# A change to a kernel

A Trainium2 kernel in raw Bass. Each change is traced through the code before it is run; then its result is given, and at the end why.

## The inputs

From the reference program:

~~~python
kernel_name = 'mk_gnn_preln_d1_gnn_r8_af5081'
_drawn_inputs = setup_inputs
def setup_inputs(seed: int=0):
    np.random.seed(seed)
    _w = jnp.asarray
    def _rec_inputs():
        import jax
        import jax.numpy as jnp
        _gk = jax.random.key(seed)
        x = -0.000202 + 1 * jax.random.normal(jax.random.fold_in(_gk, 1), (12500, 128), jnp.float32)
        src = jax.random.randint(jax.random.fold_in(_gk, 2), (200000,), 0, 12500, jnp.int32)
        dst = jax.random.randint(jax.random.fold_in(_gk, 3), (200000,), 0, 12500, jnp.int32)
        _o = jnp.argsort(dst, stable=True)
        src = src[_o]
        dst = dst[_o]
        return (x, src, dst)
    x, src, dst = _rec_inputs()
    def _L0_gnn_setup():
        import jax, jax.numpy as jnp
        import numpy as np
        N, E, F, H, L = (6250, 75000, 128, 128, 5)
        key = jax.random.key(seed)
        ks = jax.random.split(key, 16)
        s = 1.0 / np.sqrt(H)
        u = lambda k, shape: jax.random.uniform(k, shape, jnp.float32, -s, s)
        return {'x': jax.random.normal(ks[0], (N, F), jnp.float32), 'edge_index': jax.random.randint(ks[1], (2, E), 0, N, jnp.int64), 'enc_w1': u(ks[2], (H, F)), 'enc_b1': u(ks[3], (H,)), 'enc_w2': u(ks[4], (H, H)), 'enc_b2': u(ks[5], (H,)), 'conv_w': u(ks[6], (L, H, H)), 'gru_wih': u(ks[7], (3 * H, H)), 'gru_whh': u(ks[8], (3 * H, H)), 'gru_bih': u(ks[9], (3 * H,)), 'gru_bhh': u(ks[10], (3 * H,)), 'dec_w1': u(ks[11], (H, H)), 'dec_b1': u(ks[12], (H,)), 'dec_w2': u(ks[13], (F, H)), 'dec_b2': u(ks[14], (F,))}
    _L0_gnn_all = _L0_gnn_setup()
    _L0_gnn_in = {k: v for k, v in _L0_gnn_all.items() if k in ('enc_w1', 'enc_b1', 'enc_w2', 'enc_b2', 'conv_w', 'gru_wih', 'gru_whh', 'gru_bih', 'gru_bhh', 'dec_w1', 'dec_b1', 'dec_w2', 'dec_b2')}
    del _L0_gnn_all
    return {'x': x, 'src': src, 'dst': dst, 'L0_gnn_enc_w1': _L0_gnn_in['enc_w1'], 'L0_gnn_enc_b1': _L0_gnn_in['enc_b1'], 'L0_gnn_enc_w2': _L0_gnn_in['enc_w2'], 'L0_gnn_enc_b2': _L0_gnn_in['enc_b2'], 'L0_gnn_conv_w': _L0_gnn_in['conv_w'], 'L0_gnn_gru_wih': _L0_gnn_in['gru_wih'], 'L0_gnn_gru_whh': _L0_gnn_in['gru_whh'], 'L0_gnn_gru_bih': _L0_gnn_in['gru_bih'], 'L0_gnn_gru_bhh': _L0_gnn_in['gru_bhh'], 'L0_gnn_dec_w1': _L0_gnn_in['dec_w1'], 'L0_gnn_dec_b1': _L0_gnn_in['dec_b1'], 'L0_gnn_dec_w2': _L0_gnn_in['dec_w2'], 'L0_gnn_dec_b2': _L0_gnn_in['dec_b2']}
def setup_inputs(seed=0):
    import zlib
    import numpy as np
    out = dict(_drawn_inputs(seed))
    spreads = {}
    factors = {'L0_gnn_enc_w1': 3.444,
     'L0_gnn_enc_b1': 5.835,
     'L0_gnn_enc_w2': 3.867,
     'L0_gnn_enc_b2': 9.198,
     'L0_gnn_conv_w': 4.2,
     'L0_gnn_gru_wih': 2.715,
     'L0_gnn_gru_whh': 21.298,
     'L0_gnn_gru_bih': 200.0,
     'L0_gnn_gru_bhh': 200.0,
     'L0_gnn_dec_b1': 8.0,
     'L0_gnn_dec_b2': 4.985}
    for name, (base, spread) in spreads.items():
        noise = np.random.default_rng([zlib.crc32(name.encode()), seed]).standard_normal(out[name].shape)
        drawn = base * np.exp(spread * noise) if base else spread * noise
        out[name] = jnp.asarray(drawn.astype(out[name].dtype))
    for name, factor in factors.items():
        out[name] = (out[name] * factor).astype(out[name].dtype)
    return out
~~~

## The kernel

This version passes the check below. Parts that the changes do not touch are left out, as marked.

~~~python
from contextlib import ExitStack
import concourse.bass as bass
from concourse import mybir
P = 128
F32 = mybir.dt.float32
F32R = mybir.dt.float32r
BF16 = mybir.dt.bfloat16
FP16 = mybir.dt.float16
U8 = mybir.dt.uint8
U16 = mybir.dt.uint16
I16 = mybir.dt.int16
I32 = mybir.dt.int32
ALU = mybir.AluOpType
ACT = mybir.ActivationFunctionType
AX_X = mybir.AxisListType.X
N_NODES = 12500
N_EDGES = 200000
LAYERS = 5
H = 128
EPS = 1e-5
X_PARTS = 4
CHUNK = 512
J = CHUNK // P
CHUNKS = -(-N_NODES // CHUNK)
LAST = CHUNKS - 1
LAST_J = -(-(N_NODES - LAST * CHUNK) // P)
NODES_PAD = LAST * CHUNK + LAST_J * P
BLOCKS = NODES_PAD // P
TILES = -(-N_EDGES // P)
GT = 8
GROUPS = -(-TILES // GT)
GROUP_NODES = NODES_PAD // GROUPS
TILE_NODES = GROUP_NODES // GT
MARGIN = 64
ROWS = P
WINDOW = GROUP_NODES + 2 * MARGIN
PLACE = 2 * H
OLD = WINDOW - GROUP_NODES
STEPS = CHUNK // GROUP_NODES
ITER_TILES = STEPS * GT
TAIL_GROUPS = GROUPS - LAST * STEPS
SLOTS = 4
TILE_COLS = CHUNKS * ITER_TILES
# ... lines 44 to 50 stand in the diff
STRIP_UNITS = PIECES * len(UNITS)
RING_UNITS = 2 * len(UNITS)
PORTIONS = PIECES // 2
PORTION = 2 * PIECE
AHEAD, FRONT, LIGHT = 6, 12, 7
FIRST_BUILT, FIRST_STRIP, FIRST_PORTION = 6, 9, 0
SUB = 4
SUBS = DENSE_CHUNKS * CHUNK // SUB
SET = 4
SET_PAIRS = SET // 2
PAIR_NODES = 2 * SUB
CHUNK_PAIRS = CHUNK // PAIR_NODES
CHUNK_SETS = CHUNK_PAIRS // SET_PAIRS
ALL_PAIRS = DENSE_CHUNKS * CHUNK_PAIRS
SETS = DENSE_CHUNKS * CHUNK_SETS
EIGHTH = 64
EIGHTHS = CHUNK // EIGHTH
HALF = EIGHTH // 2
EIGHTH_PAIRS = EIGHTH // PAIR_NODES
ALL_EIGHTHS = DENSE_CHUNKS * EIGHTHS
ROW = PIECE * EIGHTH
COUNT_BANKS = 3
G_LAST = 7
HOTS = 2
KEYS = BLOCKS * SUB
KEY_SETS = CHUNK // SUB
GRAIN = 16
WIN_ROWS = N_EDGES // GRAIN + 8
FIRST_COLS = -(-TILE_COLS // P)
KEY_BANKS = -(-2 * DENSE_CHUNKS * P // CHUNK)
def cuts(n, parts):
    return [(n * i + parts - 1) // parts for i in range(parts + 1)]
X_AT = cuts(LAST, X_PARTS)
assert GROUP_NODES * GROUPS == NODES_PAD and GROUPS % SLOTS == 0 and STEPS == 2 * SLOTS and TAIL_GROUPS == SLOTS
assert PLACE + WINDOW + ROWS // 2 <= CHUNK
assert MARGIN <= GROUP_NODES and TILE_NODES * GT == GROUP_NODES and FIRST_DENSE < DENSE_CHUNKS
assert PIECE * PIECES == BLOCKS and PIECES % 2 == 0 and KEYS <= CHUNK and KEYS < 2048
assert LAST % (2 * X_PARTS) == 0 and ALL_EIGHTHS % 2 == 0 and SET == 4
W_FOLD, W_HH, W_ENC1, W_ENC2, W_DEC1, W_DEC2 = 0, 3, 7, 8, 10, 11
W_CONV = (9, 6, 12, 13, 14)
W_BLOCKS = 15
W_LATER = 7
B_ENC1, B_ENC2, B_IH, B_HH, B_DEC1 = 0, 1, 2, 5, 8
B_COLS = 9
R, Z, N = 0, 1, 2
DUMP_ROWS = P
G_STEPS = 11
N_LOADS = 4
N_EDGE_LOADS = 4
N_CONSTS = 14
N_FLAGS = 5
def tiles_of(c, s):
    return min(GT, TILES - (c * STEPS + s) * GT) if isinstance(c, int) else GT
def in_turn(a, b):
    n = len(a) + len(b)
    both = [(len(a) and (2 * i + 1) * n / len(a), True, x) for i, x in enumerate(a)]
    both += [(len(b) and (2 * i + 1) * n / len(b), False, x) for i, x in enumerate(b)]
    return [(first, x) for _, first, x in sorted(both)]
def in_stages(*stages, between=None):
    for number in range(CHUNKS + len(stages) - 1):
        for s in reversed(range(len(stages))):
            chunk = number - s
            if stages[s] and 0 <= chunk <= LAST:
                stages[s](chunk, LAST_J if chunk == LAST else J)
        if between:
            between(number)
def wait(engine, semaphore, value):
    if not isinstance(value, int) or value > 0:
        engine.wait_ge(semaphore, value)
class Stage:
    def __init__(self, layer):
        self.layer = layer
        self.first = layer == 0
        self.dense = FIRST_DENSE if self.first else DENSE_CHUNKS
        self.c0 = self.dense
        self.gathered_chunks = LAST - self.dense
        self.steps = GROUPS - self.dense * STEPS
        self.n_pieces = self.dense * PIECES
        self.end = self.steps - LIGHT
        first, end = (self.c0 - 1, STEPS - 1), (LAST, TAIL_GROUPS - 1)
        self.groups = [divmod(g, STEPS) for g in range(first[0] * STEPS + first[1], end[0] * STEPS + end[1] + 1)]
        self.halves = 2 * (end[0] + 1) - (2 * first[0] + first[1] // SLOTS)
        self.staged = end[0] + 1 - first[0]
        self.moves = LAST - self.c0
        self.old_loads = (CHUNKS, 0) if self.first else (self.dense + 1, self.gathered_chunks)
        earlier = [Stage(n) for n in range(layer)]
        self.v = layer * CHUNKS
        self.group = sum(len(e.groups) for e in earlier) - (first[0] * STEPS + first[1])
        self.half = sum(e.halves for e in earlier) - (2 * first[0] + first[1] // SLOTS)
        self.iteration = sum(e.staged for e in earlier) - first[0]
        self.moved = sum(e.moves for e in earlier)
        self.move0 = self.moved - self.c0
        self.strips = sum(e.dense for e in earlier)
        self.old = [sum(e.old_loads[i] for e in earlier) for i in range(2)]
        self.tiles_before = [sum(tiles_of(c, s) for e in earlier for c, s in e.groups if s % SLOTS == slot) for slot in range(SLOTS)]
        self.spread_gru()
    def sets_to(self, step):
        if step < FIRST_BUILT:
            return -(-CHUNK_SETS * (step + 1) // FIRST_BUILT)
        return min(SETS, CHUNK_SETS - (CHUNK_SETS - SETS) * (step + 1 - FIRST_BUILT) // (self.end - FIRST_BUILT))
    def units_to(self, step):
        all_units = self.dense * STRIP_UNITS
        return max(0, min(all_units, -(-all_units * (step + 1 - FIRST_STRIP) // (self.end - FIRST_STRIP))))
    def widened_to(self, step):
        if step < FIRST_STRIP - 1:
            return 0
        return min(self.dense * STRIP_UNITS, self.units_to(step) + len(UNITS))
    def pieces_to(self, step):
        if step >= self.end:
            return self.n_pieces + (0 if self.layer == LAYERS - 1 else min(AHEAD, step + 1 - self.end))
        if self.first:
            return self.units_to(step) // len(UNITS)
        return FRONT - (FRONT - self.n_pieces) * (step + 1) // self.end
    def pieces_at(self, step):
        before = AHEAD if step < 0 else self.pieces_to(step - 1)
        return [divmod(m, PIECES) for m in range(before, self.pieces_to(step))]
    def strip_end(self, i):
        return next(t for t in range(-1, self.steps) if self.pieces_to(t) >= (i + 1) * PIECES)
    def spread_gru(self):
        ready = [(self.strip_end(i) + 2, i) for i in range(self.dense)]
        ready += [((d + 1) * STEPS + (2 if d < self.gathered_chunks - 1 else 1), self.dense + d) for d in range(self.gathered_chunks)]
        self.gru_at, at = {}, -3
        for step, chunk in sorted(ready) + [(self.steps, LAST)]:
            at = self.gru_at[chunk] = max(step, at + 3)
        self.order = sorted(self.gru_at, key=lambda chunk: self.gru_at[chunk])
        for i in range(self.dense - 1):
            assert self.gru_at[i] + 1 <= self.strip_end(i + 1)
        assert self.gru_at[LAST - 1] + 3 == self.gru_at[LAST] == self.steps
    def active(self, step):
        return [(chunk, step - self.gru_at[chunk] + 1) for chunk in self.order if 1 <= step - self.gru_at[chunk] + 1 <= G_LAST]
    def gathered(self, c, s):
        if not isinstance(c, int):
            at = self.c0 + 1
            return c * (2 * 16 * GT) + (self.gathered(at, s) - at * 2 * 16 * GT)
        slot = s % SLOTS
# ... lines 186 to 197 stand in the diff
        return (i + self.strips) * STRIP_UNITS + (p * len(UNITS) + u)
    def pieces_loaded(self, i, p):
        return (i + self.strips) * (16 * PIECES // 2) + 16 * (p // 2 + 1)
    def old_loaded(self, d, kind):
        return d * 16 + 16 * (self.old[kind] + 1)
def gnn(nc, x, src, dst, dst_next, firsts, group_firsts, dst_rows, windows, weights, biases, dec_b2, out):
    table = [nc.dram_tensor(f"table{i}", (NODES_PAD, 2 * H), F32, kind="Internal").ap() for i in range(2)]
    folded = nc.dram_tensor("folded", (LAYERS, P, 3 * H), F32, kind="Internal").ap()
    states = nc.dram_tensor("states", (CHUNKS, P, CHUNK), F32, kind="Internal").ap()
    adjacency = nc.dram_tensor("adjacency", (DENSE_CHUNKS, P, PIECES, EIGHTHS * ROW), U8, kind="Internal").ap()
    keys = nc.dram_tensor("keys", (P, 2 * SUBS), F32, kind="Internal").ap()
    sums = nc.dram_tensor("sums", (NODES_PAD + DUMP_ROWS, H), F32, kind="Internal").ap()
    def chunk_rows(rows, c, j):
        if j == J:
            return rows[0:LAST * CHUNK, :].rearrange("(c j p) f -> c p j f", p=P, j=J)[c, :, :, :]
        return rows[LAST * CHUNK:NODES_PAD, :].rearrange("(j p) f -> p j f", p=P)
    def by_tile(tile, j, f=H):
        return tile[:, 0:j * f].rearrange("p (j f) -> p j f", f=f)
    ctx = ExitStack()
    with ctx:
        def sb(name, shape, dt=F32):
            return ctx.enter_context(nc.sbuf_tensor(name, shape, dt))
        def ps(name):
            return ctx.enter_context(nc.psum_tensor(name, [P, CHUNK], F32))
        def sem(name):
            return ctx.enter_context(nc.semaphore(name))
        w = sb("w", [P, W_BLOCKS * H])
        b = sb("b", [P, B_COLS])
        b_rz = sb("b_rz", [P, 2])
        b2_all = sb("b2_all", [P, H])
        ones_all = sb("ones_all", [P, P])
        ones_bf = sb("ones_bf", [P, 1], BF16)
        identity = sb("identity", [P, P])
        src_all = sb("src_all", [P, TILE_COLS], I16)
        dst_rel = sb("dst_rel", [P, TILE_COLS], BF16)
        numbers = sb("numbers", [P, WINDOW], BF16)
        place_cols = sb("place_cols", [P, GROUP_COLS])
        flags = sb("flags", [P, N_FLAGS])
        n_outside = sb("n_outside", [1, 1], I32)
        src_stage = sb("src_stage", [P, ITER_TILES], I32)
        dst_stage = sb("dst_stage", [P, ITER_TILES])
        rows = sb("rows", [P, H])
        place = sb("place", [P, WINDOW])
        running = sb("running", [P, SUM_COLS])
        chunk_sum = sb("chunk_sum", [P, CHUNK])
        strip_sum = sb("strip_sum", [P, CHUNK])
        h_old = [sb("h_old0", [P, CHUNK]), sb("h_old1", [P, CHUNK])]
        gate_r = sb("gate_r", [P, CHUNK])
        gate_z = sb("gate_z", [P, CHUNK])
        gate_n = sb("gate_n", [P, CHUNK])
        diff = sb("diff", [P, CHUNK])
        h_new = sb("h_new", [P, CHUNK])
        pre_n = gate_r
        table_stage = sb("table_stage", [P, J * 2 * H])
        by_half = table_stage[:, :].bitcast(F32R).rearrange("p (j i f) -> p j i f", i=2, f=H)
        first_states = [h_new, chunk_sum]
        relu_h, decT = gate_n, diff
        out_stage = table_stage[:, 0:CHUNK]
        x_stage = table_stage[:, CHUNK:2 * CHUNK]
        x_norm, xT, encT = gate_r, gate_z, gate_n
        early_room = ExitStack()
        room = early_room.enter_context(nc.sbuf_tensor("room", [P, ROOM + HOT_ROOM], F32))
        early_room.close()
        parts = sb("parts", [P, BLOCKS, 2, H], F32R)
        counts = sb("counts", [P, 2, PIECE, CHUNK], F32R)
        raw = sb("raw", [P, 2, EIGHTHS, ROW], U8)
        messages = sb("messages", [P, SLOTS, GT, 2, H], F32R)
        selection = sb("selection", [P, 2, GT, ROWS], F32R)
        taken = [0]
        def carve(elements, dt=F32, size=4):
            at = taken[0]
            taken[0] += (elements * size + 3) // 4
            assert taken[0] <= ROOM
            piece = room[:, at:taken[0]]
            return piece if dt is F32 else piece.bitcast(dt)
        first_room = carve(NODES_PAD + DUMP_ROWS)
        x_rows = first_room[:, 0:NODES_PAD]
        zeros = first_room
        dst_f = carve(TILE_COLS)
        stats = carve(BLOCKS * 6).rearrange("p (k s) -> p k s", s=6)
# ... lines 278 to 420 left out
        parts_loaded = [sem(f"parts_loaded{i}") for i in range(PORTIONS)]
# ... lines 422 to 444 left out
        def choose(engine, general, first_layer, layers):
# ... lines 446 to 448 left out
            with engine.Else():
                first_layer(Stage(0))
                for layer in range(1, LAYERS):
                    layers(Stage(layer))
        @block.sync
        def _(sp):
# ... lines 455 to 457 left out
                a, e = X_AT[i] * J, (X_AT[i + 1] * J if i < X_PARTS - 1 else BLOCKS)
                sp.dma_start(x_rows[:, a * H:e * H].rearrange("p (k f) -> p k f", f=H),
                             x[a * P:e * P, :].rearrange("(k p) f -> p k f", p=P)).then_inc(x_loaded[i], 16)
            def turn(count):
                if not isinstance(count, int):
                    sp.sem_inc(turns[3], 1)
            def store_state(c, j, ready, count):
                sp.wait_ge(ready, count)
                turn(count)
                sp.dma_start(states[c, :, 0:j * P], h_new[:, 0:j * P]).then_inc(state_stored, 16)
            def store_table(t, u, c, j):
                sp.wait_ge(table_out, u + 1)
                turn(u)
                sp.dma_start(chunk_rows(table[t], c, j), by_tile(table_stage, j, 2 * H)).then_inc(table_stored, 16)
            def load_x(n, c, j):
                wait(sp, out_ready, n)
                turn(n)
                sp.dma_start(by_tile(x_stage, j), chunk_rows(x, c, j)).then_inc(x_again, 16)
            def store_out(n, c, j):
                sp.wait_ge(out_ready, n + 1)
                turn(n)
                sp.dma_start(chunk_rows(out, c, j), by_tile(out_stage, j)).then_inc(out_stored, 16)
            sp.wait_ge(fold_out, LAYERS)
            sp.dma_start(folded.rearrange("l p e -> p l e"), fold_stage).then_inc(fold_stored, 16)
            sp.wait_ge(fold_stored, 16)
            def load_fold(layer):
                if layer > 0:
                    sp.wait_ge(gates_ps, 4 * CHUNKS * layer)
                sp.dma_start(w[:, W_FOLD * H:(W_FOLD + 3) * H], folded[layer, :, :]).then_inc(fold_loaded, 16)
            load_fold(0)
            for c in range(CHUNKS):
                j = LAST_J if c == LAST else J
                sp.wait_ge(h0_ready, c + 1)
                sp.dma_start(states[c, :, 0:j * P], first_states[c % 2][:, 0:j * P]).then_inc(first_states_stored[c % 2], 16)
                sp.wait_ge(table_out, c + 1)
                sp.dma_start(chunk_rows(table[0], c, j), by_tile(first_stages[c % 2], j, 2 * H)).then_inc(first_tables_stored[c % 2], 16)
            for u in range(2):
                sp.wait_ge(first_states_stored[u], 16 * ((CHUNKS + 1 - u) // 2))
                sp.wait_ge(first_tables_stored[u], 16 * ((CHUNKS + 1 - u) // 2))
            sp.sem_inc(state_stored, 16 * CHUNKS)
            sp.sem_inc(table_stored, 16 * CHUNKS)
            def load_old(c, j, buffer, last_use):
                if last_use is not None:
                    sp.wait_ge(gru, 5 * last_use + 3)
                    turn(last_use)
                sp.dma_start(h_old[buffer][:, 0:j * P], states[c, :, 0:j * P]).then_inc(h_loaded[buffer], 16)
            def new_state(layer, v, n, c, j):
                if layer < LAYERS - 1:
                    store_state(c, j, gru, 5 * v + 5)
                else:
                    load_x(n, c, j)
            def new_table(layer, v, n, c, j):
                if layer < LAYERS - 1:
                    store_table((layer + 1) % 2, v + CHUNKS, c, j)
                else:
                    store_out(n, c, j)
            def store_eighth(e):
                sp.wait_ge(counts_out, (e + 1) * EIGHTH_PAIRS)
                c, q = divmod(e, EIGHTHS)
                sp.dma_start(adjacency[c, :, :, q * ROW:(q + 1) * ROW], eighth_rows[:, e % 2, :, :]).then_inc(counts_stored[e % 2], 16)
            def load_keys(c):
                wait(sp, hot, (c - 1) * CHUNK_SETS)
                sp.dma_start(chunk_keys[c % 2].rearrange("p (i s) -> p i s", i=2),
                             keys.rearrange("p (i c s) -> c p i s", i=2, s=KEY_SETS)[c, :, :, :]).then_inc(keys_loaded[c % 2], 16)
            def load_piece(k, i, p):
                wait(sp, expanded, (i + k.strips) * STRIP_UNITS + (p - 2) * len(UNITS) + len(UNITS))
                if k.first and p == 0:
                    for u in range(2):
                        sp.wait_ge(counts_stored[u], 16 * (i + 1) * EIGHTHS // 2)
                sp.dma_start(raw[:, p % 2, :, :].rearrange("p q e -> p (q e)"), adjacency[i, :, k.piece(i, p), :]).then_inc(raw_loaded[p % 2], 16)
            def load_portion(layer, portion, stored):
                sp.wait_ge(table_stored, 16 * (CHUNKS * layer + stored + 1))
                a = portion * PORTION
                sp.dma_start(parts[:, a:a + PORTION, :, :].rearrange("p k i f -> p k (i f)").bitcast(F32),
                             table[layer % 2][a * P:(a + PORTION) * P, :].rearrange("(k p) f -> p k f", p=P)).then_inc(parts_loaded[portion], 16)
            def last_chunk_of(portion):
                return min(LAST, ((portion + 1) * PORTION - 1) // J)
            def next_portion(k, portion):
                if k.layer < LAYERS - 1:
                    sp.wait_ge(unit_used, (k.strips + k.dense - 1) * STRIP_UNITS + (portion + 1) * 2 * len(UNITS))
# ... lines 538 to 550 stand in the diff
                    i, p = divmod(i * PIECES + p + 2, PIECES)
                    if i < k.dense:
                        load_piece(k, i, p)
                    else:
                        load_piece(following, i - k.dense, p)
                sp.wait_ge(state_stored, 16 * CHUNKS)
                sp.wait_ge(keys_out, KEY_BANKS)
                sp.dma_start(keys, edge_keys).then_inc(keys_stored, 16)
                sp.wait_ge(keys_stored, 16)
                load_keys(0)
                load_keys(1)
                sp.wait_ge(key_cols_there, 1)
                load_old(k.order[0], J, 0, None)
                def states_and_tables(step):
                    for chunk, t in k.active(step):
                        n, j = k.order.index(chunk), LAST_J if chunk == LAST else J
                        if t == 4:
                            if n + 1 < CHUNKS:
                                after = k.order[n + 1]
                                load_old(after, LAST_J if after == LAST else J, 0, n)
                            new_state(0, n, None, chunk, j)
                        if t == 5:
                            new_table(0, n, None, chunk, j)
                def after_unit(n):
                    n += len(UNITS)
                    if n < k.dense * STRIP_UNITS and n % len(UNITS) == len(UNITS) - 1:
                        load_after(*divmod(n // len(UNITS), PIECES))
                def after_set(m):
                    done = (m + 1) * SET_PAIRS
                    if done % EIGHTH_PAIRS == 0:
                        store_eighth(done // EIGHTH_PAIRS - 1)
                    if (m + 1) % CHUNK_SETS == 0 and 2 <= (m + 1) // CHUNK_SETS + 1 < DENSE_CHUNKS:
                        load_keys((m + 1) // CHUNK_SETS + 1)
                for step in range(k.steps):
                    work = in_turn(range(k.units_to(step - 1), k.units_to(step)), range(k.sets_to(step - 1), k.sets_to(step)))
                    if not work:
                        states_and_tables(step)
                    for at, (is_unit, n) in enumerate(work):
                        if at == min(2, len(work) - 1):
                            states_and_tables(step)
                        if is_unit:
                            after_unit(n)
                        else:
                            after_set(n)
                    if 0 <= step - FIRST_PORTION < PORTIONS:
                        load_portion(0, step - FIRST_PORTION, LAST)
                    if step == FIRST_STRIP - 1:
                        load_piece(k, 0, 0)
                        load_piece(k, 0, 1)
                        load_after(0, 0)
                    if step >= k.end:
                        for i, p in k.pieces_at(step):
                            load_after(i, p)
                    if step == k.end + 1:
                        sp.wait_ge(built, ALL_PAIRS)
                        sp.dma_start(w[:, W_DEC1 * H:(W_DEC2 + 1) * H], weights[:, W_DEC1 * H:(W_DEC2 + 1) * H]).then_inc(weights_again, 16)
                    next_portions(k, step)
                for step in range(k.steps, k.steps + G_LAST):
                    states_and_tables(step)
                load_fold(1)
                next_portion(k, PORTIONS - 1)
            def layers(k):
                layer, c0 = k.layer, k.c0
                last_layer = layer == LAYERS - 1
                following = None if last_layer else Stage(layer + 1)
                def load_after(i, p):
                    i, p = divmod(i * PIECES + p + 2, PIECES)
                    if i < DENSE_CHUNKS:
                        load_piece(k, i, p)
                    elif following:
                        load_piece(following, i - DENSE_CHUNKS, p)
                def states_and_tables(step):
                    for chunk, t in k.active(step):
                        v, n, j = k.v + k.order.index(chunk), k.order.index(chunk), LAST_J if chunk == LAST else J
                        if t == 4:
                            new_state(layer, v, n, chunk, j)
                            if chunk < DENSE_CHUNKS - 1:
                                load_old(chunk + 1, J, 0, v)
                            if chunk == DENSE_CHUNKS - 1:
                                load_old(LAST, LAST_J, 0, v)
# ... lines 631 to 647 left out
                next_portion(k, PORTIONS - 1)
# ... lines 649 to 747 left out
        def _(act):
# ... lines 749 to 866 left out
            def first_layer(k):
                following = Stage(1)
                def gru_steps(step, *now):
                    for chunk, t in k.active(step):
                        n, j = k.order.index(chunk), LAST_J if chunk == LAST else J
# ... lines 872 to 877 left out
                def unit_after(n):
# ... lines 879 to 882 left out
                    if n < k.dense * STRIP_UNITS:
                        i, m = divmod(n, STRIP_UNITS)
                        expand_unit(k, i, *divmod(m, len(UNITS)))
                for step in range(k.steps):
# ... lines 887 to 901 left out
                    if step >= k.end:
                        for i, p in k.pieces_at(step):
                            expand(following, i - k.dense, p)
                            if p == 0:
                                strip_done(k, k.dense - 1)
                for step in range(k.steps, k.steps + G_LAST):
                    gru_steps(step, 2, 3, 4)
            def layers(k):
                layer = k.layer
                following = None if layer == LAYERS - 1 else Stage(layer + 1)
# ... lines 912 to 918 left out
                def gru_steps(step):
                    active = k.active(step)
                    for chunk, t in active:
                        if t != 3:
                            chunk_step(layer, t, k.v + k.order.index(chunk), k.order.index(chunk), LAST_J if chunk == LAST else J)
                    for chunk, t in active:
                        if t == 3:
                            chunk_step(layer, t, k.v + k.order.index(chunk), k.order.index(chunk), LAST_J if chunk == LAST else J)
# ... lines 927 to 954 left out
        def _(dve):
# ... lines 956 to 1196 left out
            def first_layer(k):
                c0 = k.c0
                def gru_steps(step):
                    for chunk, t in k.active(step):
                        n, j = k.order.index(chunk), LAST_J if chunk == LAST else J
# ... lines 1202 to 1220 left out
                for step in range(k.steps):
# ... lines 1222 to 1233 left out
                    else:
                        add_previous(k, c, s, sum_used=k.order.index(c - 2) if c > c0 + 1 else None)
# ... lines 1236 to 1260 left out
            def layers(k):
                layer, c0 = k.layer, k.c0
                def gru_steps(step):
                    for chunk, t in k.active(step):
                        h = h_old[0 if chunk < DENSE_CHUNKS or chunk == LAST else 1]
                        chunk_step(layer, t, k.v + k.order.index(chunk), k.order.index(chunk), LAST_J if chunk == LAST else J, h)
# ... lines 1267 to 1272 left out
                for step in range(k.steps):
# ... lines 1274 to 1279 left out
                    else:
                        add_previous(k, c, s, sum_used=k.v + k.order.index(c - 2) if c > c0 + 1 else k.v - 1)
# ... lines 1282 to 1341 left out
        def _(pe):
# ... lines 1343 to 1484 left out
            def first_layer(k):
                c0 = k.c0
                following = Stage(1)
                def gru_steps(step, *now):
                    for chunk, t in k.active(step):
                        n, j = k.order.index(chunk), LAST_J if chunk == LAST else J
                        if chunk == LAST:
                            a, complete = running, (agg_added, 2 * (k.group + GROUPS))
                        elif chunk < k.dense:
# ... lines 1494 to 1503 left out
                for step in range(k.steps):
# ... lines 1505 to 1517 left out
                    if step >= k.end:
                        for i, p in k.pieces_at(step):
                            sum_piece(following, i - k.dense, p)
# ... lines 1521 to 1538 left out
            def layers(k):
                layer, c0 = k.layer, k.c0
                last_layer = layer == LAYERS - 1
                following = None if last_layer else Stage(layer + 1)
# ... lines 1543 to 1557 left out
                def gru_steps(step):
                    for chunk, t in k.active(step):
                        n = k.order.index(chunk)
# ... lines 1561 to 1613 left out
BUILD_ROOM = (PORTIONS - 2) * PORTION * 2 * H
# ... lines 1615 to 1658 left out
~~~

## The check

Each version is built for the chip and then run in the instruction-level simulator with its race detector on. The run must end, and the outputs must be finite and agree with the reference within bounds. A version can fail by a data race, a semaphore race, a deadlock, NaN or inf, wrong values, a read of memory that it has not written, or a refusal by the build. The simulator fills memory that was never written with NaN and refuses most reads of bytes that still belong to an earlier tile.

## Change 1, to the kernel above

~~~diff
--- before.py
+++ after.py
@@ -44,7 +44,7 @@
 GROUP_COLS = CHUNKS * STEPS
 SUM_COLS = CHUNK + MARGIN
 DENSE_CHUNKS = 13
-FIRST_DENSE = 10
+FIRST_DENSE = 11
 PIECE = 7
 PIECES = BLOCKS // PIECE
 UNITS = ((0, 4), (4, 7))
@@ -186,12 +186,12 @@
         return 16 * (self.tiles_before[slot] + sum(tiles_of(*g) for g in self.groups if g <= (c, s) and g[1] % SLOTS == slot))
     def number_of(self, chunk):
         return self.order.index(chunk)
-    def late_portion(self):
-        return (self.dense * J - 1) // PORTION
+    def late_portions(self):
+        return list(range((self.dense - 1) * J // PORTION, (self.dense * J - 1) // PORTION + 1))
     def piece(self, i, p):
         if not self.first and isinstance(i, int) and i == 0:
-            late = (Stage(self.layer - 1).late_portion(), PORTIONS - 1)
-            order = [portion for portion in range(PORTIONS) if portion not in late] + list(late)
+            late = Stage(self.layer - 1).late_portions() + [PORTIONS - 1]
+            order = [portion for portion in range(PORTIONS) if portion not in late] + late
             return 2 * order[p // 2] + p % 2
         return p
     def unit(self, i, p, u):
@@ -538,13 +538,14 @@
                     stored = max(k.number_of(c) for c in range(portion * PORTION // J, last_chunk_of(portion) + 1))
                     load_portion(k.layer + 1, portion, stored)
             def next_portions(k, step):
-                late = k.late_portion()
+                late = k.late_portions()
                 for portion in range(PORTIONS - 1):
                     used = (k.dense - 1) * PIECES + 2 * portion + 2
-                    if portion != late and k.pieces_to(step - 2) < used <= k.pieces_to(step - 1):
+                    if portion not in late and k.pieces_to(step - 2) < used <= k.pieces_to(step - 1):
                         next_portion(k, portion)
                 if step == k.gru_at[k.dense - 1] + 5:
-                    next_portion(k, late)
+                    for portion in late:
+                        next_portion(k, portion)
             def first_layer(k):
                 following = Stage(1)
                 def load_after(i, p):
~~~

### Trace

1. Hunks in order.
 - `FIRST_DENSE` 10 → 11: changes `Stage(0).dense`, `c0`, `steps`, `end`, `gru_at`, and the offsets that later layers inherit (`strips`, `group`, `half`, `moved`, `iteration`, `tiles_before`).
 - `late_portion()` → `late_portions()`: a list of portions touching chunk `dense-1`. `piece` reorders strip 0 of the next layer, so it touches `adjacency` and `parts` indices.
 - `next_portions`: skips every late portion, then loads them at `gru_at[dense-1] + 5`. It touches `parts`, `parts_loaded`, `table_stored` and `unit_used`.

2. Constants: CHUNKS 25, LAST 24, J 4, LAST_J 2, BLOCKS 98, GROUPS 196, STEPS 8, PIECES 14, PORTIONS 7, PORTION 14, STRIP_UNITS 28. For stage 0 now: c0 = 11, gathered_chunks = 13, steps = 196 − 88 = 108, n_pieces = 154, end = 101, 308 units. The assertion `FIRST_DENSE < DENSE_CHUNKS` gives 11 < 13.

3. Does `spread_gru` still satisfy its assertions? `units_to(step)` = ceil(308·(step−8)/92). Strip ends for i = 0..10 come out at 17, 25, 33, 42, 50, 58, 67, 75, 83, 92, 100, so the ready steps are 19, 27, 35, 44, 52, 60, 69, 77, 85, 94, 102. Gathered chunks 11..22 are ready at 10, 18, …, 98, and chunk 23 at 105. With spacing of at least 3, chunks 0, 1, 2, 3 and 4 move to 21, 29, 37, 45 and 53, and chunk 5 to 61. The rest stay, ending 22→98, 10→102, 23→105, 24→108. For `gru_at[i] + 1 <= strip_end(i + 1)`: 22≤25, 30≤33, 38≤42, 46≤50, 54≤58, 62≤67, 70≤75, 78≤83, 86≤92, 95≤100. The last assertion is 105+3 = 108 = steps. All hold.

4. Late lists. Dense 11: range(40//14, 43//14+1) = [2, 3]. Dense 13: 48//14 = 3 and 51//14 = 3 give [3], which equals the former 51//14. Layers after the first therefore keep their schedule, and only the stage 0 to 1 hand-over changes.

5. Is the order for layer 1's strip 0 a permutation? late = [2, 3, 6], order = [0, 1, 4, 5, 2, 3, 6], seven distinct entries. Pieces 0..5 use portions 0, 1, 4; pieces 6..11 use 5, 2, 3; pieces 12, 13 use 6. No block is dropped or doubled. The `PORTIONS - 1` entry cannot already be in either late list, since 3 is their greatest.

6. Is any piece wanted before its portion can load? Ahead pieces: `pieces_to` is 155 at step 101, then 160 at step 106 and after. So only portions 0, 1, 4 are read before layer 0's tail. Their triggers: `used` = 140 + 2·portion + 2, i.e. 142, 144, 150, and 152 for portion 5. `pieces_to(97)` = 298//2 = 149, `pieces_to(98)` = 302//2 = 151, `pieces_to(99)` = 305//2 = 152. Portion 4 is issued at step 99 and portion 5 at step 100; 0 and 1 earlier. Each value falls in exactly one half-open interval, so each is loaded once.

7. What do these loads wait for? Order indices: chunk 3 is 8, chunk 6 is 14, chunk 17 is 11, chunk 20 is 17, chunk 10 is 22, chunk 23 is 23. Portion 0 covers chunks 0–3 (index 8), portion 1 chunks 3–6 (14), portion 4 chunks 14–17 (11), portion 5 chunks 17–20 (17). The latest is chunk 20, whose table store is issued at t = 5, step 86, before step 100. Portions 2 (chunks 7–10) and 3 (chunks 10–13) both need index 22.

8. Could the late branch be missed or block its own queue? The trigger is step 102 + 5 = 107, and `range(k.steps)` ends at 107, so it fires on the last trip. Chunk 10 has t = 5 at step 106, so `new_table(0, 22, ...)` stands ahead on the same queue. Both loads wait for `table_stored` ≥ 16·(25+22+1) = 768. Chunk 23's store has t = 5 at step 109, issued afterwards. The 768 can only be met by all 48 completed stores, so the Trainium skill's DMA page warning about increments of a later in-flight DMA filling a count does not bite. The queue does not wait on anything it issues later.

9. Is `parts` overwritten while still being read? `next_portion` waits `unit_used` ≥ 10·28 + (portion+1)·4: 292 for portion 2, 296 for portion 3. Stage 0's `piece` returns p, so the units of portion 3 in strip 10 are 280+12..280+15, finished at count 296. The wait covers the last readers. Both loads write disjoint 14-block ranges and raise their own `parts_loaded` semaphore once.

10. Portion 3 now lands later. Its first layer 1 reader is piece 10, in layer 1's step −1 batch (`AHEAD` 6 to `FRONT` 12). The load is issued at step 107, before `load_fold(1)` and the portion 6 load. The reader's wait line in `sum_unit` is left out; the semaphore is per portion, and each portion still gets one increment of 16 per layer, so a count per layer is unchanged.

11. The `raw` prefetch. The last in-strip unit gives piece 153+2 = 155 → `load_piece(following, 0, 1)`. `pieces_at(101)` = [(11, 0)], and `load_after` gives 156 → following (0, 2). The sequence is contiguous. The wait on `expanded` uses following.strips = 11: 308 + (p−2)·2 + 2, which matches `unit(...)`. Buffer parity uses p % 2 and PIECES is even, so an odd strip count does no harm.

12. Does a strip overtake the adjacency build? `sets_to` spreads 384 sets over end − 6 = 95 steps. Chunk 1 is built by step 13 and its first piece loads at unit 23, step 15. Chunk 2: 21 against 24. Chunk 10: 85 against 91. Chunk 0: step 5 against 8. `load_piece` also waits `counts_stored` ≥ 16·(i+1)·4 for p = 0. Chunks 11 and 12 are first read in layer 1; the printed guard does not name them, as it did not name 10 to 12 formerly, and now one fewer chunk rests on the left-out lines. `built` at step 102 follows `sets_to(100)` = 416.

13. Rotating indices. Stage 0 groups: 87..195, 109 of them against 117; both are 5 mod 8, so slots agree. Halves 29 against 31, both odd. `moves` 13 and `staged` 15 change parity, but later layers already have odd values (11, 13), so both parities occur in passing layers. Up to 4 units a step is the later layers' rate too (170 pieces over 85 steps). Users of these offsets are largely left out.

14. No buffer shape depends on `FIRST_DENSE` in the printed lines, and `BUILD_ROOM` is unchanged. No printed caller of `late_portion` remains; left-out lines cannot be checked.

15. Weighing: the riskiest new access is the late load of portion 3 beside portion 2. It is ordered by `unit_used` 296 and `table_stored` 768, with chunk 10's store already queued at step 106. No fault was reached; what remains is hidden code depending on the stage 0 counts. The forecast is a pass.

Verdict before the run: it passes the check (chance of passing: 83 in 100).

### Result

The version passed the check. It also gave the right result on a Trainium2 chip.

## Why change 1 passed

A near version deadlocked:

~~~text
DeadlockException: Deadlock detected!
simulate(): machine quiescent with 37 timeline(s) still parked — deadlock:
  core 0 I-10071: parked on SemWait { wait: SyncWait { sync_type: semaphore, id: 175, ant_name: Some("raw_loaded0"), wait_mode: sem_ge_imm, wait_value: Some(1216), wait_reg: None }, receive_overhead_ns: 4 }
  core 0 I-1180: parked on SemWait { wait: SyncWait { sync_type: semaphore, id: 169, ant_name: Some("table_stored"), wait_mode: sem_ge_imm, wait_value: Some(768), wait_reg: None }, receive_overhead_ns: 0 }
[cut]
~~~

From that version to this one:

~~~diff
--- before.py
+++ after.py
@@ -187,10 +187,10 @@
     def number_of(self, chunk):
         return self.order.index(chunk)
-    def late_portion(self):
-        return (self.dense * J - 1) // PORTION
+    def late_portions(self):
+        return list(range((self.dense - 1) * J // PORTION, (self.dense * J - 1) // PORTION + 1))
     def piece(self, i, p):
         if not self.first and isinstance(i, int) and i == 0:
-            late = (Stage(self.layer - 1).late_portion(), PORTIONS - 1)
-            order = [portion for portion in range(PORTIONS) if portion not in late] + list(late)
+            late = Stage(self.layer - 1).late_portions() + [PORTIONS - 1]
+            order = [portion for portion in range(PORTIONS) if portion not in late] + late
             return 2 * order[p // 2] + p % 2
         return p
@@ -539,11 +539,12 @@
                     load_portion(k.layer + 1, portion, stored)
             def next_portions(k, step):
-                late = k.late_portion()
+                late = k.late_portions()
                 for portion in range(PORTIONS - 1):
                     used = (k.dense - 1) * PIECES + 2 * portion + 2
-                    if portion != late and k.pieces_to(step - 2) < used <= k.pieces_to(step - 1):
+                    if portion not in late and k.pieces_to(step - 2) < used <= k.pieces_to(step - 1):
                         next_portion(k, portion)
                 if step == k.gru_at[k.dense - 1] + 5:
-                    next_portion(k, late)
+                    for portion in late:
+                        next_portion(k, portion)
             def first_layer(k):
                 following = Stage(1)
~~~

With `FIRST_DENSE = 11` the last dense chunk of layer 0 is 10, blocks 40 to 43. Portions are 14 blocks, so it touches portion 2 (28..41) and portion 3 (42..55). `stored` is 22 for both, and `load_portion` waits for `table_stored` of 16·(25+22+1) = 768. Chunk 10's own `store_table` is issued by the same sync program at step 106 (`gru_at` 102, t = 5).

The list `[2, 3]` holds both loads back to step 107, behind that store. The near version's `late_portion()` gave only 43//14 = 3. Portion 2, with `used` = 146, was then issued when `pieces_to(step - 1)` reached 146, at step 96. Its wait for 768 stood ahead of the store that had to supply it.

The message shows `table_stored` 768. `raw_loaded0` 1216 is 76 loads, the 76th being piece 150; by the end of step 96's work the queue had issued loads only up to piece 149. The pairing of instructions is likely, since the message gives no engines.

With `FIRST_DENSE = 10`, chunk 9 (blocks 36 to 39) lay wholly in portion 2, so a single number sufficed. The rule comes from the code, confirmed by the message: a wait in one program must not precede the instruction in it that satisfies it.

The trace in hindsight. The forecast was right. Steps 7 and 8 decided it: both portions need order index 22, and their loads stand behind chunk 10's store at step 106. The trace did not work out that portion 2, left in the ordinary branch, would be issued at step 96.

Step 12 is false in "Chunk 10: 85 against 91": 352 sets are reached at step 84, since 384·79/95 = 319.3 rounds up to 320. The margin only grows.

Steps 10, 12, 13 and 14 rested partly on left-out lines: the wait in `sum_unit`, the guard for chunks 11 and 12, the users of the offsets and unseen callers. The simulator pass settles these for the simulator's check, and the chip run gave a right result.

To carry over. When a chunk count moves, recompute which load portions the last chunk straddles, and check that every load waiting for that chunk's store is issued after the store on the same queue.
